# A change to a kernel

A Trainium2 kernel in raw Bass. Each change is traced through the code before it is run; then its result is given, and at the end why.

## The inputs

The reference program's inputs, by name, type and shape:

~~~text
x: float32 [64, 3, 96, 96]
cls_tok: float32 [1, 1, 192]
L0_tok_W: float32 [192, 768]
L0_tok_b: float32 [192]
L0_attn_W_Q: float32 [12, 192, 64]
L0_attn_b_Q: float32 [12, 64]
L0_attn_W_K: float32 [12, 192, 64]
L0_attn_b_K: float32 [12, 64]
L0_attn_W_V: float32 [12, 192, 64]
L0_attn_b_V: float32 [12, 64]
L0_attn_W_O: float32 [12, 64, 192]
L0_attn_b_O: float32 [192]
L0_ffn_gate_w: float32 [192, 8]
L0_ffn_gate_b: float32 [8]
L0_ffn_w1: float32 [8, 192, 768]
L0_ffn_b1: float32 [8, 768]
L0_ffn_w2: float32 [8, 768, 192]
L0_ffn_b2: float32 [8, 192]
~~~

## The kernel

This version passes the check below. Parts that the changes do not touch are left out, as marked.

~~~python
import concourse.bass as bass
from concourse import mybir
from contextlib import ExitStack
def vit_tower_kernel(nc, x, cls_tok, tok_w, tok_b, w_q, b_q, w_k, b_k, w_v, b_v, w_o, b_o,
                     gate_w, gate_b, w1, b1, w2, b2, out):
    fp32, bf16 = mybir.dt.float32, mybir.dt.bfloat16
    fp32r = mybir.dt.float32r
    i32, u32 = mybir.dt.int32, mybir.dt.uint32
    ALU = mybir.AluOpType
    ACT = mybir.ActivationFunctionType
    AX = mybir.AxisListType
    P = 128
    NI, C, IMG, _ = x.shape
    D, F_IN = tok_w.shape
    KER = 16
    STEP = IMG // KER
    T = STEP * STEP + 1
    H, _, DH = w_q.shape
    HD = H * DH
    E, _, F = w1.shape
    D1 = D - P
    KF = F_IN // P
    ROWS_A = P // NI
    GROUPS = STEP // ROWS_A
    TILES_A = GROUPS * STEP
    G3 = 3
    TT = G3 * T
    NT = -(-NI // G3)
    NIT = NT // 2
    NTOK = NI * T
    NPAD = NT * TT
    LAST = NTOK - (NT - 1) * TT
    HC = H // 2
    HB = 4
    NG = H // HB
    KH = F // P
    W2T = 2 * TT
    ROW = D + 2
    REGION = NTOK + P
    NTILE = (2 * NTOK - E) // P + E
    U = 4
    EPS = 1e-5
    CAUSAL = -1e5 * DH ** 0.5
    FAR = -1e30
    assert NTILE % U == 0 and NT % 2 == 0 and ROWS_A * NI == P
# ... lines 46 to 51 stand in the diff
    with ctx:
        def sb(name, shape, dt=fp32):
            return ctx.enter_context(nc.sbuf_tensor(name, shape, dt))
        def sem(name):
            return ctx.enter_context(nc.semaphore(name))
# ... lines 57 to 91 stand in the diff
        ld_bias, tables = sem("ld_bias"), sem("tables")
        ld_w, ld_w1, ld_w2 = sem("ld_w"), sem("ld_w1"), sem("ld_w2")
# ... lines 94 to 99 stand in the diff
            def sema(name):
                return ca.enter_context(nc.semaphore(name))
# ... lines 102 to 107 stand in the diff
            st = [sba(f"st{i}", [P, 6]) for i in range(3)]
            mv = [sba(f"mv{i}", [P, 2]) for i in range(3)]
            ve = [sba(f"ve{i}", [P, 1]) for i in range(3)]
            rs = [sba(f"rs{i}", [P, 1]) for i in range(3)]
            clsr = sba("clsr", [NI, D])
            clsn = sba("clsn", [NI, D])
            clsbo = sba("clsbo", [NI, D])
# ... lines 115 to 120 stand in the diff
            tr_done, emb_done, lt_done = sema("tr_done"), sema("emb_done"), sema("lt_done")
            px_act, px_dve = sema("px_act"), sema("px_dve")
            h_done, mv_done, rs_done, xn_done = sema("h_done"), sema("mv_done"), sema("rs_done"), sema("xn_done")
            xt_out, hbo_done, dve_link, pool_link = sema("xt_out"), sema("hbo_done"), sema("dve_link_a"), sema("pool_link_a")
# ... lines 125 to 130 stand in the diff
                def load_images(g):
                    for r in range(ROWS_A):
                        row0 = (g * ROWS_A + r) * KER
# ... lines 134 to 140 left out
                sp.dma_start(tokb[:, :], tok_b.rearrange("(a d) -> a d", a=1).partition_broadcast(P)).then_inc(ld_bias, 16)
                sp.dma_start(bo[:, :], b_o.rearrange("(a d) -> a d", a=1).partition_broadcast(P)).then_inc(ld_bias, 16)
                load_images(1)
                sp.wait_ge(xc_done, STEP)
                load_images(2)
                for g in range(GROUPS):
                    sp.wait_ge(hbo_done, STEP * (g + 1))
                    for r in range(ROWS_A):
                        t0 = 1 + (g * ROWS_A + r) * STEP
# ... lines 150 to 159 stand in the diff
            @block.scalar
            def _(act):
                for k in range(KF):
# ... lines 163 to 179 stand in the diff
                act.dma_start(gw1[D1:D1 + 1, :], gate_b.rearrange("(a e) -> a e", a=1)).then_inc(ld_small, 16)
                act.dma_start(b2s[:, :, :].rearrange("p e d -> p (e d)"),
                              b2.rearrange("(a e) d -> a (e d)", a=1).partition_broadcast(P)).then_inc(ld_small, 16)
                act.wait_ge(const_pool, 2)
                act.dma_start(acc[NTOK:NTOK + P, :], zrow[:, :]).then_inc(w_acc0, 16)
                for s in range(TILES_A + 3):
                    if s < TILES_A:
                        act.wait_ge(tr_done, s + 1)
                        if s >= 2:
                            act.wait_ge(emb_done, s - 1)
                        nc.scalar.copy(pxt[s % 2][:, 0:4, :], bank[2 * (s % 2)][:, :]).then_inc(px_act, 1)
# ... lines 191 to 208 stand in the diff
            def _(pool):
                pool.memset(ident[:, :], 0.0).then_inc(pool_link, 1)
                pool.wait_ge(pool_link, 1)
                pool.affine_select(out=ident[:, :], in_=ident[:, :], compare_op=ALU.not_equal, fill=1.0,
# ... lines 213 to 222 stand in the diff
                pool.wait_ge(pool_link, 3)
                m4 = maskf[:, :].rearrange("q (h k) -> q h k", h=HB)
                m5 = maskf[:, :].rearrange("q (h b k) -> q h b k", h=HB, b=G3)
                pool.affine_select(out=m4, in_=m4, compare_op=ALU.is_ge, fill=CAUSAL, base=0,
                                   pattern=[[0, HB], [-1, TT]], channel_multiplier=1).then_inc(pool_link, 1)
                pool.wait_ge(pool_link, 4)
                pool.affine_select(out=m5, in_=m5, compare_op=ALU.is_ge, fill=FAR, base=T - 1,
                                   pattern=[[0, HB], [T, G3], [0, T]], channel_multiplier=-1).then_inc(pool_link, 1)
# ... lines 231 to 245 left out
                for n in range(TILES_A):
                    g, pj = divmod(n, STEP)
# ... lines 248 to 255 left out
            def _(dve):
                links = [0]
                def link(ins):
                    links[0] += 1
                    ins.then_inc(dve_link, 1)
                    dve.wait_ge(dve_link, links[0])
                def gather(s):
                    g, pj = divmod(s, STEP)
# ... lines 264 to 267 left out
                    nc.vector.tensor_copy(xc[s % 2][:, :].rearrange("p (m k) -> p m k", k=KER),
                                          xin[g % 2].rearrange("p (m j k) -> p m j k", j=STEP, k=KER)[:, :, pj, :]
                                          ).then_inc(xc_done, 1)
                gather(0)
                gather(1)
# ... lines 273 to 279 stand in the diff
                        nc.vector.tensor_scalar(clsn[:, :], clsr[:, :], mv[2][0:NI, 0:1], rs[2][0:NI, 0:1],
                                                ALU.subtract, ALU.mult).then_inc(cls_xn, 1)
                        dve.wait_ge(const_pool, 6)
# ... lines 283 to 287 left out
                        nc.vector.tensor_scalar(slot0[:, :], iota8[:, :], float(REGION), None, ALU.mult).then_inc(const_dve, 1)
                        dve.wait_ge(ld_bias, 32)
                    if s < TILES_A:
                        dve.wait_ge(tr_done, s + 1)
                        if s >= 2:
                            dve.wait_ge(emb_done, s - 1)
# ... lines 294 to 301 stand in the diff
                        nc.vector.tensor_scalar(xn[n % 2][:, :], hraw[n % 2][:, :], mv[n % 2][:, 0:1], rs[n % 2][:, 0:1],
                                                ALU.subtract, ALU.mult).then_inc(xn_done, 1)
                    n = s - 1
                    if 0 <= n < TILES_A:
# ... lines 306 to 309 left out
                        nc.vector.tensor_tensor(hraw[n % 2][:, :], bank[4 + n % 2][:, 0:D], tokb[:, :], ALU.add).then_inc(h_done, 1)
# ... lines 311 to 314 left out
            def _(pe):
# ... lines 316 to 321 left out
                for s in range(TILES_A + 3):
                    if s < TILES_A:
# ... lines 324 to 327 left out
                        for k in range(KF):
                            last = nc.tensor.transpose(bank[2 * (s % 2) + k // 4][:, (k % 4) * P:(k % 4 + 1) * P],
# ... lines 330 to 336 left out
                    if 0 <= n < TILES_A:
# ... lines 338 to 341 left out
                        for k in range(KF):
                            last = nc.tensor.matmul(bank[4 + n % 2][:, 0:D], pxt[n % 2][:, k, :], wtok[:, k, :],
                                                    start=(k == 0), stop=(k == KF - 1))
                        last.then_inc(emb_done, 1)
                    n = s - 3
# ... lines 347 to 353 stand in the diff
        with ExitStack() as cb:
            def sbb(name, shape, dt=fp32):
# ... lines 356 to 362 stand in the diff
            mx = [sbb(f"mx{j}", [TT, H]) for j in range(2)]
            pt = [sbb(f"pt{g}", [TT, HB, TT]) for g in range(NG)]
            z = [sbb(f"z{j}", [TT, H, DH]) for j in range(2)]
# ... lines 366 to 389 left out
            padrow = sbb("padrow", [P, ROW])
            padid = sbb("padid", [P, 1], i32)
            cntf, cnti = sbb("cntf", [1, E]), sbb("cnti", [1, E], i32)
# ... lines 393 to 400 stand in the diff
            full = [semb(f"full{b}") for b in range(8)]
            free = [semb(f"free{b}") for b in range(8)]
            xs_ready, ones_done, row1_done = semb("xs_ready"), semb("ones_done"), semb("row1_done")
            even_done, scored, sub_done, exp_done = semb("even_done"), semb("scored"), semb("sub_done"), semb("exp_done")
            h2_done, mvb_done, rsb_done, xnb_done = semb("h2_done"), semb("mvb_done"), semb("rsb_done"), semb("xnb_done")
            mask_done, dl_done, el_done = semb("mask_done"), semb("dl_done"), semb("el_done")
            slot_done, row_done = semb("slot_done"), semb("row_done")
            scat = [semb(f"scat{j}") for j in range(2)]
            xr_free = [semb(f"xr_free{j}") for j in range(2)]
            settled = {e.engine: semb(f"settled{n}") for n, e in enumerate((nc.vector, nc.gpsimd))}
            hb_in = [semb(f"hb_in{j}") for j in range(2)]
            acc_w = [semb(f"acc_w{j}") for j in range(2)]
# ... lines 413 to 418 stand in the diff
            def head_of(g, n):
                return 2 * n + g if g < 2 else 2 * HB + n
# ... lines 421 to 426 left out
            def _(sp):
# ... lines 428 to 454 left out
                sp.dma_start(w1b[D1:D1 + 2, :, :].rearrange("a e f -> a (e f)"), b1_split[:, :]).then_inc(b1_in, 16)
                store_h2(NIT - 1, 0)
                store_h2(NIT - 1, 1, LAST)
# ... lines 458 to 475 stand in the diff
                    nc.gpsimd.tensor_scalar(veb[j][:, :], mvb[j][:, 1:2], EPS, None, ALU.add).then_inc(pool_linkb, 1)
                    pool.wait_ge(pool_linkb, i * 2 + (j + 1))
                    nc.gpsimd.tensor_tensor(rsb[j][:, :], veb[j][:, :], mhalf[0:TT, :], ALU.pow).then_inc(rsb_done, 1)
                def next_tokens(i):
                    pool.wait_ge(full[1], turn(i, PROJ_JOBS, PROJ_JOBS))
                    settle(pool)
                    copy_tokens(i + 1)
                def row_copies(i, j):
# ... lines 484 to 486 left out
                    for k in range(2):
                        last = nc.gpsimd.tensor_copy(xr[j][k][:, D + 1:D + 2], idtab[0:TT, bass.ds(i * 2 + j, 1)])
# ... lines 489 to 502 left out
                def body(i, tail=True, more=True):
                    if tail:
                        row_copies(i - 1, 0)
                        rstd(i - 1, 1)
                        row_copies(i - 1, 1)
                    if more:
                        next_tokens(i)
                    if tail:
                        for j in range(2):
                            send_rows(i - 1, j)
                    rstd(i, 0)
                    if tail:
                        rows_left(i - 1)
# ... lines 516 to 535 left out
            def _(act):
# ... lines 537 to 539 left out
                def qk_out(i, n):
# ... lines 541 to 553 left out
                def x2_out(i, k, j):
                    act.wait_ge(full[7], turn(i, TAIL_JOBS, k))
                    nc.scalar.copy(x2t0[j][:, :], bank[7][:, 0:TT])
                    nc.scalar.copy(x2t1[j][0:D1, :], bank[7][0:D1, TT:2 * TT]).then_inc(free[7], 1)
                def gate_exp(i, j):
                    act.wait_ge(dl_done, i * 2 + (j + 1))
                    nc.scalar.activation(el[j][:, 0:1], dl[j][:, :], ACT.Exp).then_inc(el_done, 1)
                def high_b(e):
# ... lines 562 to 568 stand in the diff
                    v_out(i, 0)
# ... lines 570 to 575 stand in the diff
                    pt_out(i, 6, 1, 1)
                    probs(i, 1)
                    fill(i + 1, 0)
                    pt_out(i, 6, 2, 2)
                    fill(i + 1, 1)
                    fill(i + 1, 2)
                    pt_out(i, 5, 4, 0)
                    pt_out(i, 6, 4, 1)
                    if tail:
                        gate_exp(i - 1, 1)
                    fill(i + 1, 3)
                    zt_out(i, 5, 5, 0, 0, 4)
                    pt_out(i, 5, 6, 2)
# ... lines 589 to 595 stand in the diff
                act.wait_ge(ones_done, 2)
                for n in range(HC):
                    qk_out(0, n)
                body(0, tail=False)
# ... lines 600 to 617 stand in the diff
                count = {"att": 0, "tail": 0}
# ... lines 619 to 622 left out
                def link_tail(i, ins):
                    count["tail"] += 1
                    ins.then_inc(tail_link, 1)
                    dve.wait_ge(tail_link, i * TAIL_LINKS + count["tail"])
                def sub_max(i, j):
                    dve.wait_ge(scored, i * 2 + (j + 1))
                    for g in range(NG):
                        sv = bank[2 + g][0:TT, 0:HB * TT].rearrange("q (h k) -> q h k", h=HB)
                        last = nc.vector.reduce_max(mx[j][:, g * HB:(g + 1) * HB], sv, AX.X)
                    link_att(i, last)
                    for g in range(NG):
                        sv = bank[2 + g][0:TT, 0:HB * TT].rearrange("q (h k) -> q h k", h=HB)
                        mb = mx[j][:, g * HB:(g + 1) * HB].rearrange("q (h o) -> q h o", o=1).to_broadcast([TT, HB, TT])
                        last = nc.vector.tensor_tensor(pr[j][:, g * HB:(g + 1) * HB, :], sv, mb, ALU.subtract)
# ... lines 637 to 661 left out
                def route(i, k, j):
# ... lines 663 to 670 left out
                    for n in range(2):
                        last = nc.vector.tensor_scalar(msk[j][:, n, :], iota8[0:TT, :], ixf[j][:, n:n + 1], None, ALU.is_equal)
                    link_tail(i, last)
                    nc.vector.tensor_tensor(mskb[j][:, :], msk[j][:, 0, :], msk[j][:, 1, :], ALU.add).then_inc(mask_done, 1)
                def slots(i, k, j):
# ... lines 676 to 678 left out
                    for n in range(2):
                        last = nc.vector.tensor_tensor_reduce(out=s8[j][:, 1 + n, :], in0=msk[j][:, n, :], in1=s8[j][:, 0, :],
# ... lines 681 to 691 left out
                def low_b(e):
                    dve.wait_ge(hib_done, e + 1)
                    w = w1bl[0:D1, e * F:(e + 1) * F]
                    nc.vector.tensor_tensor(w, w1b[0:D1, e, :], w1bh[0:D1, e * F:(e + 1) * F].bitcast(fp32), ALU.subtract)
                def low_a(e):
# ... lines 697 to 702 stand in the diff
                        norm(i - 1, 0)
                    sub_max(i, 0)
                    if tail:
                        o_out(i - 1, 5, 9, 1)
                        route(i - 1, 2, 0)
                        norm(i - 1, 1)
                    sub_max(i, 1)
                    if tail:
                        route(i - 1, 4, 1)
                    z_out(i, 5, 2, 0, 0)
                    z_out(i, 5, 3, 0, 1)
                    if tail:
                        slots(i - 1, 5, 0)
                    z_out(i, 6, 3, 0, 2)
                    if tail:
                        slots(i - 1, 6, 1)
                        weights(i - 1, 0)
# ... lines 720 to 734 stand in the diff
                    count["tables"] += 1
                    ins.then_inc(link_b, 1)
                    dve.wait_ge(link_b, count["tables"])
# ... lines 738 to 770 left out
                nc.vector.tensor_tensor(b1hl[:, 1, :].bitcast(fp32r), b1r[:, :], b1hl[:, 0, :], ALU.subtract).then_inc(b1_ready, 1)
                dve.wait_ge(iotas, 1)
                nc.vector.tensor_copy(tif[:, :], tii[:, :])
# ... lines 774 to 788 stand in the diff
                nc.vector.tensor_copy(padtab[:, :], slot0[0:1, :]).then_inc(tables, 1)
# ... lines 790 to 819 stand in the diff
                        mm(bank[2 + g][0:TT, 0:HB * TT], identb[:, :], mask[:, :], start=True, stop=True)
                    def head(g, n):
                        h = head_of(g, n)
                        rows = slice(DH * (h % 2), DH * (h % 2 + 1))
# ... lines 824 to 834 left out
                    for n in range(HB):
                        last = head(1, n)
                    last.then_inc(scored, 1)
                def pt_job(i, b, k, j, g):
                    pe.wait_ge(exp_done, i * 2 + (j + 1))
                    start(i, b, ROT_JOBS, k)
                    for n in range(HB):
                        last = nc.tensor.transpose(bank[b][0:TT, n * TT:(n + 1) * TT], pr[j][:, g * HB + n, :], ident[0:TT, 0:TT])
# ... lines 843 to 880 left out
                def body(i, tail=True, more=True):
# ... lines 882 to 930 left out
                        qk_proj(i + 1, 5)
# ... lines 932 to 938 stand in the diff
                for c in range(HC):
                    qk_proj(0, c)
                body(0, tail=False)
# ... lines 942 to 952 left out
        with ExitStack() as cc:
            def sbc(name, shape, dt=fp32):
# ... lines 955 to 961 stand in the diff
            xhl = [sbc(f"xhl{u}", [P, P], fp32r) for u in range(2)]
            xh1 = [sbc(f"xh1{u}", [D1 + 2, P], fp32r) for u in range(2)]
            hid = sbc("hid", [P, F])
            hidt = sbc("hidt", [P, KH, P])
            ysum = [sbc(f"ysum{u}", [P, D]) for u in range(2)]
# ... lines 967 to 973 stand in the diff
            y_full, y_added, y_scaled = semc("y_full"), semc("y_added"), semc("y_scaled")
            sent = [semc(f"sent{u}") for u in range(U)]
            added = semc("added")
            out_w = semc("out_w")
# ... lines 978 to 980 left out
            def _(sp):
# ... lines 982 to 989 stand in the diff
                        load_rows((i + 1) * U + u, u)
                sp.wait_ge(added, NTILE + U)
                sp.dma_start(out.rearrange("b t d -> (b t) d"), acc[0:NTOK, :]).then_inc(out_w, 16)
                sp.wait_ge(out_w, 16)
            @block.gpsimd
            def _(pool):
                pool.sem_inc(added, U)
# ... lines 997 to 1007 left out
            def _(act):
                def step(i, u):
                    t = i * U + u
                    act.wait_ge(h_full, t + 1)
                    for n in range(2):
                        last = nc.scalar.activation(hid[:, n * F // 2:(n + 1) * F // 2],
# ... lines 1014 to 1028 left out
                def body(i, more=True):
                    for u in range(U):
                        rest(i, u)
                        if u < U - 1:
                            step(i, u + 1)
                        elif more:
                            step(i + 1, 0)
                        scale(i, u)
# ... lines 1037 to 1040 left out
            def _(dve):
# ... lines 1042 to 1074 left out
                def body(i, more=True):
                    for u in range(U):
                        rest(i, u)
                        if u < U - 2:
                            rows_in(i, u + 2)
                        elif more:
                            rows_in(i + 1, u + 2 - U)
                        add_bias(i, u)
                with dve.Fori(0, NLOOP - 1) as i:
                    body(i)
                body(NLOOP - 1, more=False)
# ... lines 1086 to 1092 stand in the diff
                    pe.wait_ge(xt_ready, t + 1)
                    nc.tensor.transpose(bank[0][:, 0:P], xq[u][:, 0:P], ident[:, :])
                    nc.tensor.transpose(bank[0][0:D1, P:2 * P], xq[u][:, P:D], ident[:, :]).then_inc(xt_full, 1)
                def up(i, u, e):
# ... lines 1097 to 1099 left out
                    for n in range(2):
                        o = bank[1 + 2 * (u % 2) + n][:, 0:F // 2]
                        cols = bass.ds(e * F + n * F // 2, F // 2)
# ... lines 1103 to 1106 left out
                        last = mm(o, xh1[v][:, :], w1bl[:, cols], start=False, stop=True)
                    last.then_inc(h_full, 1)
                def transpose_hidden(i, u):
                    t = i * U + u
                    pe.wait_ge(gelu_done, t + 2)
                    for k in range(KH):
                        last = nc.tensor.transpose(bank[5 + k // 4][:, (k % 4) * P:(k % 4 + 1) * P],
# ... lines 1114 to 1116 left out
                def down(i, u, e):
# ... lines 1118 to 1121 left out
                    for k in range(KH):
                        last = mm(bank[7][:, 0:D], hidt[:, k, :], w2_f[:, bass.ds(e * (KH * D) + k * D, D)],
# ... lines 1124 to 1127 left out
                def body(i, more=True):
                    for u in range(U):
                        transpose_hidden(i, u)
                        if u < U - 2:
                            transpose_rows(i, u + 2)
                        elif more:
                            transpose_rows(i + 1, u + 2 - U)
                        if u < U - 1:
                            up(i, u + 1, expert(i * U + u + 1))
# ... lines 1137 to 1146 stand in the diff
_INS = ["x", "cls_tok", "L0_tok_W", "L0_tok_b", "L0_attn_W_Q", "L0_attn_b_Q", "L0_attn_W_K", "L0_attn_b_K",
        "L0_attn_W_V", "L0_attn_b_V", "L0_attn_W_O", "L0_attn_b_O", "L0_ffn_gate_w", "L0_ffn_gate_b",
        "L0_ffn_w1", "L0_ffn_b1", "L0_ffn_w2", "L0_ffn_b2"]
def kernel(**inputs):
# ... lines 1151 to 1160 left out
    tokens = (side // 16) ** 2 + 1
# ... lines 1162 to 1165 left out
~~~

## The check

Each version is built for the chip and then run in the instruction-level simulator with its race detector on. The run must end, and the outputs must be finite and agree with the reference within bounds. A version can fail by a data race, a semaphore race, a deadlock, NaN or inf, wrong values, a read of memory that it has not written, or a refusal by the build. The simulator fills memory that was never written with NaN and refuses most reads of bytes that still belong to an earlier tile.

## Change 1, to the kernel above

~~~diff
--- before.py
+++ after.py
@@ -46,6 +46,7 @@
     resid = nc.dram_tensor("resid", [NI, T, D], fp32).ap()
     resid_rows = resid.rearrange("b t d -> (b t) d")
     acc = nc.dram_tensor("acc", [NTOK + P, D], fp32).ap()
+    bqkv_split = nc.dram_tensor("bqkv_split", [2, 3 * HD], fp32).ap()
     b1_split = nc.dram_tensor("b1_split", [2, E * F], fp32).ap()
     queue = nc.dram_tensor("queue", [(E + 1) * REGION, ROW], fp32).ap()
     ctx = ExitStack()
@@ -57,35 +58,39 @@
         bank = [ctx.enter_context(nc.psum_tensor(f"bank{i}", [P, 512], fp32)) for i in range(8)]
         ident = sb("ident", [P, P])
         identb = sb("identb", [TT, TT], bf16)
-        maskf = sb("maskf", [TT, HB * TT])
         mask = sb("mask", [TT, HB * TT], bf16)
-        trif = sb("trif", [TT, TT])
         tri = sb("tri", [TT, TT], bf16)
         onesb = sb("onesb", [TT, P], bf16)
         mhalf = sb("mhalf", [P, 1])
         iota8 = sb("iota8", [P, E])
         idtab = sb("idtab", [P, NT])
-        front = sb("front", [P, E * F])
-        xt0, xt1 = front[:, 0:NPAD], front[0:D1 + 1, NPAD:2 * NPAD]
-        wtok = front[:, 2 * NPAD:2 * NPAD + KF * D].rearrange("p (k d) -> p k d", k=KF)
-        w1ah = front[:, :].bitcast(fp32r)
-        mid = sb("mid", [P, E * F])
-        wqk0 = mid[:, 0:2 * HD].rearrange("p (n d) -> p n d", n=2)
-        wqk1 = mid[0:D1 + 1, 2 * HD:4 * HD].rearrange("p (n d) -> p n d", n=2)
-        wv0, wv1 = mid[:, 4 * HD:5 * HD], mid[0:D1 + 1, 5 * HD:6 * HD]
-        tokb, bo = mid[:, 6 * HD:6 * HD + D], mid[:, 6 * HD + D:6 * HD + 2 * D]
-        w1bh = mid[:, :].bitcast(fp32r)
-        assert 2 * NPAD + KF * D <= E * F and 6 * HD + 2 * D <= E * F
+        tokens = sb("tokens", [P, 2 * E * F])
+        XHI, XLO, XHL, XH1 = range(4)
+        xparts = tokens[:, 0:4 * NPAD].rearrange("p (n t) -> p n t", n=4)
+        xp = tokens[:, :].bitcast(fp32r)[:, 0:4 * NPAD].rearrange("p (n t) -> p n t", n=4)
+        w1ah = tokens[:, :].bitcast(fp32r)[:, 0:E * F]
+        w1bh = tokens[:, :].bitcast(fp32r)[:, E * F:2 * E * F]
+        assert 4 * NPAD <= 2 * E * F
         wo = sb("wo", [P, HC, D])
         gw0, gw1 = sb("gw0", [P, E]), sb("gw1", [D1 + 1, E])
-        w1a, w1b = sb("w1a", [P, E, F]), sb("w1b", [P, E, F])
-        w1al = w1a[:, :, :].rearrange("p e f -> p (e f)").bitcast(fp32r)
-        w1bl = w1b[0:D1 + 2, :, :].rearrange("p e f -> p (e f)").bitcast(fp32r)
-        xw2 = sb("xw2", [P, 2 * C * KER * IMG])
-        xin = [xw2[:, g * C * KER * IMG:(g + 1) * C * KER * IMG] for g in range(2)]
-        w2s = xw2[:, 0:E * KH * D].rearrange("p (e k d) -> p e k d", e=E, k=KH)
+        w1s = sb("w1s", [P, 2 * E * F])
+        xin = [w1s[:, g * C * KER * IMG:(g + 1) * C * KER * IMG] for g in range(2)]
+        XE = 2 * C * KER * IMG
+        wtok = w1s[:, XE:XE + KF * D].rearrange("p (k d) -> p k d", k=KF)
+        tokb, bo = (w1s[:, XE + KF * D + n * D:XE + KF * D + (n + 1) * D] for n in range(2))
+        w1a = w1s[:, 0:E * F].rearrange("p (e f) -> p e f", e=E)
+        w1b = w1s[:, E * F:2 * E * F].rearrange("p (e f) -> p e f", e=E)
+        w1al = w1s[:, :].bitcast(fp32r)[:, 0:E * F]
+        w1bl = w1s[:, :].bitcast(fp32r)[0:D1 + 2, E * F:2 * E * F]
+        assert XE + KF * D + 2 * D <= 2 * E * F
+        WHI, WLO, WHH, WL1 = range(4)
+        with nc.sbuf_tensor("wp", [P, 4, 3 * HD], fp32r) as wp:
+            pass
+        w2s = sb("w2s", [P, E, KH, D])
+        assert 4 * 3 * HD <= E * KH * D
         b2s = sb("b2s", [P, E, D])
         slot0 = sb("slot0", [P, E])
+        xq = [sb(f"xq{u}", [P, ROW]) for u in range(U)]
         rowtab, exptab = sb("rowtab", [1, NTILE], i32), sb("exptab", [1, NTILE], i32)
         padtab = sb("padtab", [1, E], i32)
         ld_tokw, ld_small, ld_cls = sem("ld_tokw"), sem("ld_small"), sem("ld_cls")
@@ -94,6 +99,7 @@
         w_acc0 = sem("w_acc0")
         const_pool, const_dve = sem("const_pool"), sem("const_dve")
         N_W = 10
+        xq_in = [sem(f"xq_in{u}") for u in range(U)]
         with ExitStack() as ca:
             def sba(name, shape, dt=fp32):
                 return ca.enter_context(nc.sbuf_tensor(name, shape, dt))
@@ -102,6 +108,12 @@
             wraw0, wraw1 = sba("wraw0", [P, F_IN]), sba("wraw1", [D1, F_IN])
             pxt = [sba(f"pxt{i}", [P, KF, P]) for i in range(2)]
             xc = [sba(f"xc{i}", [P, F_IN]) for i in range(2)]
+            wraw = sba("wraw", [P, 2, 3 * HD])
+            maskf = sba("maskf", [TT, HB * TT])
+            trif = sba("trif", [TT, TT])
+            BW = 3 * HD // 96
+            braw = sba("braw", [96, BW])
+            bhl = sba("bhl", [96, 2, BW])
             hraw = [sba(f"hraw{i}", [P, D]) for i in range(2)]
             xn = [sba(f"xn{i}", [P, D]) for i in range(2)]
             hbo = [sba(f"hbo{i}", [P, STEP, D]) for i in range(2)]
@@ -115,6 +127,8 @@
             iotai = sba("iotai", [P, E], i32)
             idtabi = sba("idtabi", [P, NT], i32)
             zrow = sba("zrow", [P, D])
+            ld_bqkv, bhl_done, bhl_w, bhl_in = sema("ld_bqkv"), sema("bhl_done"), sema("bhl_w"), sema("bhl_in")
+            whi_done, xt_low = sema("whi_done"), sema("xt_low")
             x_in = [sema(f"x_in{i}") for i in range(2)]
             xc_done = sema("xc_done")
             wt_full, wt_out = sema("wt_full"), sema("wt_out")
@@ -125,6 +139,11 @@
             resid_w = [sema(f"resid_w{i}") for i in range(2)]
             cls_w, cls_mv, cls_rs, cls_xn, cls_full, cls_bo = (sema("cls_w"), sema("cls_mv"), sema("cls_rs"),
                                                                sema("cls_xn"), sema("cls_full"), sema("cls_bo"))
+            def columns(n, part, row0, row1):
+                g, pj = divmod(n, STEP)
+                t0 = 1 + g * ROWS_A * STEP + pj
+                dst = xp[row0:row1, part, 0:NTOK].rearrange("c (b t) -> c b t", t=T)
+                return dst[:, :, t0:t0 + STEP + 1:STEP].rearrange("c b r -> c r b")
             block = ca.enter_context(nc.Block())
             @block.sync
             def _(sp):
@@ -150,10 +169,16 @@
                         sp.dma_start(resid[:, t0:t0 + STEP, :].rearrange("b t d -> b (t d)"),
                                      hbo[g % 2][r * NI:(r + 1) * NI, :, :].rearrange("b t d -> b (t d)")
                                      ).then_inc(resid_w[g % 2], 16)
+                    if g == 1:
+                        sp.wait_ge(whi_done, 6)
+                        sp.wait_ge(bhl_done, 1)
+                        for n in range(2):
+                            sp.dma_start(bqkv_split[n, :].rearrange("(p k) -> p k", p=96), bhl[:, n, :]).then_inc(bhl_w, 16)
+                        sp.wait_ge(bhl_w, 32)
+                        sp.dma_start(wraw[D1:D1 + 2, 1, :], bqkv_split[:, :]).then_inc(bhl_in, 16)
                 sp.wait_ge(cls_bo, 1)
                 sp.dma_start(resid[:, 0, :], clsbo[:, :]).then_inc(cls_w, 16)
-                sp.wait_ge(xc_done, TILES_A)
-                sp.dma_start(w2s, w2.rearrange("e (k p) d -> p e k d", p=P)).then_inc(ld_w2, 16)
+                sp.wait_ge(bhl_in, 16)
                 sp.wait_ge(cls_w, 16)
                 sp.wait_ge(resid_w[0], 64)
                 sp.wait_ge(resid_w[1], 32)
@@ -163,17 +188,16 @@
                     act.wait_ge(wt_full, k + 1)
                     nc.scalar.copy(wtok[:, k, :], bank[k][:, 0:D]).then_inc(wt_out, 1)
                 act.wait_ge(x_in[0], 32)
-                for n, (w, b) in enumerate([(w_q, b_q), (w_k, b_k)]):
-                    act.dma_start(wqk0[:, n, :].rearrange("c (h e) -> c h e", h=H),
+                for n, b in enumerate((b_q, b_k, b_v)):
+                    act.dma_start(braw[32 * n:32 * (n + 1), :],
+                                  b.rearrange("h e -> (h e)").rearrange("(p k) -> p k", p=32)).then_inc(ld_bqkv, 16)
+                for n, w in enumerate((w_q, w_k, w_v)):
+                    cols = slice(n * HD, (n + 1) * HD)
+                    act.dma_start(wraw[:, 0, cols].rearrange("c (h e) -> c h e", h=H),
                                   w[:, 0:P, :].rearrange("h c e -> c h e")).then_inc(ld_w, 16)
-                    act.dma_start(wqk1[0:D1, n, :].rearrange("c (h e) -> c h e", h=H),
-                                  w[:, P:D, :].rearrange("h c e -> c h e")).then_inc(ld_w, 16)
-                    act.dma_start(wqk1[D1:D1 + 1, n, :], b.rearrange("(a h) e -> a (h e)", a=1)).then_inc(ld_w, 16)
-                act.dma_start(wv0[:, :].rearrange("c (h e) -> c h e", h=H),
-                              w_v[:, 0:P, :].rearrange("h c e -> c h e")).then_inc(ld_w, 16)
-                act.dma_start(wv1[0:D1, :].rearrange("c (h e) -> c h e", h=H),
-                              w_v[:, P:D, :].rearrange("h c e -> c h e")).then_inc(ld_w, 16)
-                act.dma_start(wv1[D1:D1 + 1, :], b_v.rearrange("(a h) e -> a (h e)", a=1)).then_inc(ld_w, 16)
+                    for r in range(2):
+                        act.dma_start(wraw[r * D1:(r + 1) * D1, 1, cols].rearrange("c (h e) -> c h e", h=H),
+                                      w[:, P:D, :].rearrange("h c e -> c h e")).then_inc(ld_w, 16)
                 act.dma_start(wo[:, :, :], w_o.rearrange("(c a) e d -> (a e) c d", a=2)).then_inc(ld_w, 16)
                 act.dma_start(gw0[:, :], gate_w[0:P, :]).then_inc(ld_small, 16)
                 act.dma_start(gw1[0:D1, :], gate_w[P:D, :]).then_inc(ld_small, 16)
@@ -191,18 +215,25 @@
                     if s == 2:
                         act.wait_ge(cls_full, 1)
                         act.wait_ge(const_pool, 5)
-                        nc.scalar.copy(xt0[:, 0:NTOK].rearrange("c (b t) -> c b t", t=T)[:, :, 0], bank[7][:, 0:NI])
-                        nc.scalar.copy(xt1[0:D1, 0:NTOK].rearrange("c (b t) -> c b t", t=T)[:, :, 0],
-                                       bank[7][0:D1, P:P + NI]).then_inc(xt_out, 1)
+                        for part, rows, off in ((XHI, P, 0), (XH1, D1, P), (XHL, D1, P)):
+                            last = nc.scalar.copy(xp[0:rows, part, 0:NTOK].rearrange("c (b t) -> c b t", t=T)[:, :, 0],
+                                                  bank[7][0:rows, off:off + NI])
+                        last.then_inc(xt_out, 1)
+                    if s == TILES_A:
+                        act.wait_ge(bhl_in, 16)
+                        nc.scalar.copy(wp[D1:D1 + 2, WL1, :], wraw[D1:D1 + 2, 1, :])
+                    m = s - 8
+                    if 0 <= m < 6:
+                        act.wait_ge(ld_w, 16 * N_W)
+                        cols = slice(m % 3 * HD, (m % 3 + 1) * HD)
+                        nc.scalar.copy(wp[:, (WHI, WHH)[m // 3], cols], wraw[:, m // 3, cols]).then_inc(whi_done, 1)
                     n = s - 3
                     if n >= 0:
                         g, pj = divmod(n, STEP)
                         act.wait_ge(lt_done, n + 1)
-                        for xt, rows, off in ((xt0, P, 0), (xt1, D1, P)):
-                            dst = xt[0:rows, 0:NTOK].rearrange("c (b t) -> c b t", t=T)
-                            t0 = 1 + g * ROWS_A * STEP + pj
-                            dst = dst[:, :, t0:t0 + STEP + 1:STEP].rearrange("c b r -> c r b")
-                            last = nc.scalar.copy(dst, bank[6 + n % 2][0:rows, off:off + P].rearrange("c (r b) -> c r b", r=ROWS_A))
+                        for part, rows, off in ((XHI, P, 0), (XH1, D1, P), (XHL, D1, P)):
+                            last = nc.scalar.copy(columns(n, part, 0, rows),
+                                                  bank[6 + n % 2][0:rows, off:off + P].rearrange("c (r b) -> c r b", r=ROWS_A))
                         last.then_inc(xt_out, 1)
                 act.wait_ge(w_acc0, 16)
             @block.gpsimd
@@ -213,10 +244,10 @@
                                    base=0, pattern=[[-1, P]], channel_multiplier=1).then_inc(const_pool, 1)
                 pool.memset(mhalf[:, :], -0.5)
                 pool.memset(zrow[:, :], 0.0).then_inc(const_pool, 1)
-                pool.memset(xt0[:, NTOK:NPAD], 0.0).then_inc(const_pool, 1)
-                pool.memset(xt1[0:D1, NTOK:NPAD], 0.0).then_inc(const_pool, 1)
+                pool.memset(xparts[:, 0:XH1, NTOK:NPAD], 0.0).then_inc(const_pool, 1)
+                pool.memset(xparts[0:D1, XH1, NTOK:NPAD], 0.0).then_inc(const_pool, 1)
                 pool.wait_ge(const_pool, 4)
-                pool.memset(xt1[D1:D1 + 1, :], 1.0).then_inc(const_pool, 1)
+                pool.memset(xparts[D1:P, XH1, :], 1.0).then_inc(const_pool, 1)
                 pool.wait_ge(const_pool, 5)
                 pool.memset(maskf[:, :], 0.0).then_inc(pool_link, 1)
                 pool.memset(trif[:, :], 1.0).then_inc(pool_link, 1)
@@ -273,7 +304,31 @@
                 dve.wait_ge(ld_cls, 16)
                 link(nc.vector.bn_stats(st[2][0:NI, :], clsr[:, :]))
                 nc.vector.bn_aggr(mv[2][0:NI, :], st[2][0:NI, :]).then_inc(cls_mv, 1)
-                for s in range(TILES_A + 2):
+                def low_tokens(n):
+                    dve.wait_ge(xt_out, n + 2)
+                    src = bank[6 + n % 2]
+                    nc.vector.tensor_tensor(columns(n, XLO, 0, P), src[:, 0:P].rearrange("c (r b) -> c r b", r=ROWS_A),
+                                            columns(n, XHI, 0, P).bitcast(fp32), ALU.subtract)
+                    nc.vector.tensor_tensor(columns(n, XHL, D1, P), src[0:D1, P:2 * P].rearrange("c (r b) -> c r b", r=ROWS_A),
+                                            columns(n, XH1, 0, D1).bitcast(fp32), ALU.subtract).then_inc(xt_low, 1)
+                for s in range(TILES_A + 4):
+                    if s == 3:
+                        dve.wait_ge(xt_out, 1)
+                        cls = xp[:, :, 0:NTOK].rearrange("c n (b t) -> c n b t", t=T)[:, :, :, 0]
+                        nc.vector.tensor_tensor(cls[:, XLO, :], bank[7][:, 0:NI], cls[:, XHI, :].bitcast(fp32), ALU.subtract)
+                        nc.vector.tensor_tensor(cls[D1:P, XHL, :], bank[7][0:D1, P:P + NI],
+                                                cls[0:D1, XH1, :].bitcast(fp32), ALU.subtract).then_inc(xt_low, 1)
+                    if s == 8:
+                        dve.wait_ge(ld_bqkv, 48)
+                        link(nc.vector.tensor_copy(bhl[:, 0, :].bitcast(fp32r), braw[:, :]))
+                        nc.vector.tensor_tensor(bhl[:, 1, :].bitcast(fp32r), braw[:, :], bhl[:, 0, :], ALU.subtract).then_inc(bhl_done, 1)
+                    m = s - 9
+                    if 0 <= m < 6:
+                        dve.wait_ge(whi_done, m + 1)
+                        cols = slice(m % 3 * HD, (m % 3 + 1) * HD)
+                        rows = (P, D1)[m // 3]
+                        nc.vector.tensor_tensor(wp[0:rows, (WLO, WL1)[m // 3], cols], wraw[0:rows, m // 3, cols],
+                                                wp[0:rows, (WHI, WHH)[m // 3], cols].bitcast(fp32), ALU.subtract)
                     if s == 1:
                         dve.wait_ge(cls_rs, 1)
                         dve.wait_ge(cls_mv, 1)
@@ -294,8 +349,10 @@
                         nc.vector.tensor_copy(pxt[s % 2][:, 4:KF, :], bank[2 * (s % 2) + 1][:, 0:(KF - 4) * P]).then_inc(px_dve, 1)
                         if s + 2 < TILES_A:
                             gather(s + 2)
+                    if s >= 4:
+                        low_tokens(s - 4)
                     n = s - 2
-                    if n >= 0:
+                    if 0 <= n < TILES_A:
                         dve.wait_ge(rs_done, n + 1)
                         if n >= 2:
                             dve.wait_ge(lt_done, n - 1)
@@ -347,7 +404,7 @@
                     if n >= 0:
                         pe.wait_ge(xn_done, n + 1)
                         if n >= 1:
-                            pe.wait_ge(xt_out, n)
+                            pe.wait_ge(xt_low, n)
                         nc.tensor.transpose(bank[6 + n % 2][:, 0:P], xn[n % 2][:, 0:P], ident[:, :])
                         nc.tensor.transpose(bank[6 + n % 2][0:D1, P:2 * P], xn[n % 2][:, P:D], ident[:, :]).then_inc(lt_done, 1)
         PROJ_JOBS, ROT_JOBS, TAIL_JOBS = 5, 9, 6
@@ -356,7 +413,7 @@
                 return cb.enter_context(nc.sbuf_tensor(name, shape, dt))
             def semb(name):
                 return cb.enter_context(nc.semaphore(name))
-            xs0, xs1 = sbb("xs0", [P, W2T]), sbb("xs1", [D1 + 1, W2T])
+            xs = sbb("xs", [P, 4, W2T], fp32r)
             qk = sbb("qk", [P, HC, 2, W2T])
             vs = [sbb(f"vs{j}", [TT, H, DH + 1]) for j in range(2)]
             pr = [sbb(f"pr{j}", [TT, H, TT]) for j in range(2)]
@@ -393,8 +450,8 @@
             tilef = sbb("tilef", [1, E])
             cum = [sbb(f"cum{n}", [1, E]) for n in range(4)]
             tii, tif = sbb("tii", [1, NTILE], i32), sbb("tif", [1, NTILE])
-            cmp = sbb("cmp", [1, NTILE, E])
-            cmpt = sbb("cmpt", [1, NTILE, E])
+            cmp, cmpt = (pr[j][0:1, :, :].rearrange("a h k -> a (h k)")[:, 0:NTILE * E].rearrange("a (t e) -> a t e", e=E)
+                         for j in range(2))
             et, before = sbb("et", [1, NTILE]), sbb("before", [1, NTILE])
             used = sbb("used", [1, NTILE])
             rowf = sbb("rowf", [1, NTILE])
@@ -413,6 +470,7 @@
             att_link, tail_link, pool_linkb = semb("att_link"), semb("tail_link"), semb("pool_link_b")
             ld_b1, b1_ready, b1_w, b1_in = semb("ld_b1"), semb("b1_ready"), semb("b1_w"), semb("b1_in")
             iotas, pads, pad_w, link_b = semb("iotas"), semb("pads"), semb("pad_w"), semb("link_b")
+            pad_w2 = semb("pad_w2")
             hia_done, hib_done = semb("hia_done"), semb("hib_done")
             def settle(engine):
                 engine.sem_inc(settled[engine.engine], 1)
@@ -458,18 +516,24 @@
                 sp.wait_ge(pads, 1)
                 sp.dma_start(queue[E * REGION:E * REGION + P, :], padrow[:, :]).then_inc(pad_w, 16)
                 sp.wait_ge(tables, 1)
-                for e in range(E):
+                for e in range(E // 2):
                     row = sp.value_load(padtab[0:1, e:e + 1], min_val=e * REGION, max_val=e * REGION + NTOK)
                     sp.dma_start(queue[bass.ds(row, P), :], padrow[:, :]).then_inc(pad_w, 16)
-                sp.wait_ge(pad_w, 16 * (E + 1))
+                sp.wait_ge(pad_w, 16 * (E // 2 + 1))
+                sp.wait_ge(pad_w2, 16 * (E // 2))
+                sp.wait_ge(tables, 2)
+                for j in range(2):
+                    sp.wait_ge(scat[j], 32 * NIT)
+                for u in range(U):
+                    row = sp.value_load(rowtab[0:1, u:u + 1], min_val=0, max_val=E * REGION)
+                    sp.dma_start(xq[u][:, :], queue[bass.ds(row, P), :]).then_inc(xq_in[u], 16)
                 sp.wait_ge(b1_in, 16)
                 for j in range(2):
                     sp.wait_ge(acc_w[j], 16 * NIT + 1)
             @block.gpsimd
             def _(pool):
                 def copy_tokens(i):
-                    nc.gpsimd.tensor_copy(xs0[:, :], xt0[:, bass.ds(i * W2T, W2T)])
-                    nc.gpsimd.tensor_copy(xs1[:, :], xt1[:, bass.ds(i * W2T, W2T)]).then_inc(xs_ready, 1)
+                    nc.gpsimd.tensor_copy(xs[:, :, :], xp[:, :, bass.ds(i * W2T, W2T)]).then_inc(xs_ready, 1)
                 def rstd(i, j):
                     pool.wait_ge(mvb_done, i * 2 + (j + 1))
                     settle(pool)
@@ -562,7 +626,7 @@
                     nc.scalar.copy(w1bh[:, e * F:(e + 1) * F], w1b[:, e, :]).then_inc(hib_done, 1)
                 def high_a(e):
                     nc.scalar.copy(w1ah[:, e * F:(e + 1) * F], w1a[:, e, :]).then_inc(hia_done, 1)
-                def body(i, tail=True, fill=qk_out):
+                def body(i, tail=True, fill=qk_out, then=lambda n: None):
                     if tail:
                         x2_out(i - 1, 1, 0)
                     probs(i, 0)
@@ -570,6 +634,7 @@
                     if tail:
                         gate_exp(i - 1, 0)
                     v_out(i, 1)
+                    then(0)
                     if tail:
                         x2_out(i - 1, 3, 1)
                     pt_out(i, 5, 1, 0)
@@ -589,7 +654,9 @@
                     fill(i + 1, 4)
                     zt_out(i, 6, 6, 0, 4, 2)
                     fill(i + 1, 5)
+                    then(1)
                     zt_out(i, 6, 8, 1, 0, 4)
+                    then(2)
                     zt_out(i, 6, 9, 1, 4, 2)
                 for b in range(2):
                     act.sem_inc(free[b], 1)
@@ -600,18 +667,30 @@
                 with act.Fori(1, NIT - 1) as i:
                     body(i)
                 act.wait_ge(ld_w1, 48)
-                body(NIT - 1, fill=lambda i, n: high_b(n))
-                high_b(6)
-                high_b(7)
+                def then(n):
+                    if n == 0:
+                        act.dma_start(w2s[:, :, :, :], w2.rearrange("e (k p) d -> p e k d", p=P)).then_inc(ld_w2, 16)
+                    elif n == 1:
+                        high_b(6)
+                        high_b(7)
+                        high_a(0)
+                    else:
+                        for e in range(1, 5):
+                            high_a(e)
+                body(NIT - 1, fill=lambda i, n: high_b(n), then=then)
                 x2_out(NIT - 1, 1, 0)
-                high_a(0)
+                high_a(5)
+                high_a(6)
                 x2_out(NIT - 1, 3, 1)
                 gate_exp(NIT - 1, 0)
-                high_a(1)
-                high_a(2)
+                high_a(7)
                 gate_exp(NIT - 1, 1)
-                for e in range(3, E):
-                    high_a(e)
+                act.wait_ge(pads, 1)
+                act.wait_ge(tables, 1)
+                for e in range(E // 2, E):
+                    row = act.value_load(padtab[0:1, e:e + 1], min_val=e * REGION, max_val=e * REGION + NTOK)
+                    act.dma_start(queue[bass.ds(row, P), :], padrow[:, :]).then_inc(pad_w2, 16)
+                act.wait_ge(pad_w2, 16 * (E // 2))
             @block.vector
             def _(dve):
                 ATT_LINKS, TAIL_LINKS = 8, 16
@@ -697,6 +776,9 @@
                     dve.wait_ge(hia_done, e + 1)
                     w = w1al[:, e * F:(e + 1) * F]
                     nc.vector.tensor_tensor(w, w1a[:, e, :], w1ah[:, e * F:(e + 1) * F].bitcast(fp32), ALU.subtract)
+                def low_parts(n0, n1):
+                    for n in range(n0, n1):
+                        (low_b if n < E else low_a)(n % E)
                 def body(i, tail=True, low=None):
                     count["att"] = count["tail"] = 0
                     if tail:
@@ -720,15 +802,16 @@
                         weights(i - 1, 1)
                         assert count["tail"] == TAIL_LINKS
                     if low:
-                        low(0)
-                        low(1)
+                        low(0, 2)
                     z_out(i, 6, 5, 1, 0)
                     if low:
-                        low(2)
+                        low(2, 3)
                     z_out(i, 5, 7, 1, 1)
+                    if low:
+                        low(3, 4)
                     z_out(i, 6, 7, 1, 2)
                     if low:
-                        low(3)
+                        low(4, 8)
                     o_out(i, 5, 8, 0)
                     assert count["att"] == ATT_LINKS
                 def link(ins):
@@ -774,15 +857,15 @@
                 body(0, tail=False)
                 with dve.Fori(1, NIT - 1) as i:
                     body(i)
-                body(NIT - 1, low=low_b)
+                body(NIT - 1, low=low_parts)
                 last_tail = NIT - 1
                 count["tail"] = 0
                 norm(last_tail, 0)
-                low_b(4)
+                low_parts(8, 11)
                 o_out(last_tail, 5, 9, 1)
                 route(last_tail, 2, 0)
                 norm(last_tail, 1)
-                low_b(5)
+                low_parts(11, 12)
                 route(last_tail, 4, 1)
                 slots(last_tail, 5, 0)
                 slots(last_tail, 6, 1)
@@ -790,30 +873,34 @@
                 weights(last_tail, 0)
                 weights(last_tail, 1)
                 tables_out()
-                low_b(6)
-                low_b(7)
-                for e in range(E):
-                    low_a(e)
+                low_parts(12, 16)
             @block.tensor
             def _(pe):
                 mm = nc.tensor.matmul
                 def start(i, b, jobs, k):
                     pe.wait_ge(free[b], turn(i, jobs, k))
+                def mm_parts(o, w, x, x_stationary):
+                    steps = ((WHI, XHI, P), (WLO, XHI, P), (WHI, XLO, P), (WHH, XHL, P), (WL1, XH1, D1 + 2))
+                    for n, (wn, xn_, rows) in enumerate(steps):
+                        pair = (w(wn, rows), x(xn_, rows))
+                        last = mm(o, *(pair[::-1] if x_stationary else pair), start=(n == 0), stop=(n == len(steps) - 1))
+                    return last
                 def qk_proj(i, c):
                     b, k = c % 2, c // 2 + 1
                     start(i, b, PROJ_JOBS, k)
                     for n in range(2):
                         o = bank[b][:, n * W2T:(n + 1) * W2T]
-                        mm(o, wqk0[:, n, c * P:(c + 1) * P], xt0[:, bass.ds(i * W2T, W2T)], start=True, stop=False)
-                        last = mm(o, wqk1[:, n, c * P:(c + 1) * P], xt1[:, bass.ds(i * W2T, W2T)], start=False, stop=True)
+                        cols = slice(n * HD + c * P, n * HD + (c + 1) * P)
+                        last = mm_parts(o, lambda part, rows: wp[0:rows, part, cols],
+                                        lambda part, rows: xp[0:rows, part, bass.ds(i * W2T, W2T)], False)
                     last.then_inc(full[b], 1)
                 def v_proj(i, j):
                     for b in range(2):
                         start(i, b, PROJ_JOBS, 4 + j)
                         o = bank[b][0:TT, 0:HD // 2]
-                        cols = slice(b * HD // 2, (b + 1) * HD // 2)
-                        mm(o, xs0[:, j * TT:(j + 1) * TT], wv0[:, cols], start=True, stop=False)
-                        mm(o, xs1[:, j * TT:(j + 1) * TT], wv1[:, cols], start=False, stop=True).then_inc(full[b], 1)
+                        cols = slice(2 * HD + b * HD // 2, 2 * HD + (b + 1) * HD // 2)
+                        mm_parts(o, lambda part, rows: wp[0:rows, part, cols],
+                                 lambda part, rows: xs[0:rows, part, j * TT:(j + 1) * TT], True).then_inc(full[b], 1)
                 def scores(i, j):
                     pe.wait_ge(sub_done, i * 2 + (j + 1))
                     for g in range(NG):
@@ -932,7 +1019,6 @@
                     zt_job(i, 6, 8, 1, 0, 4, [(6, 5), (5, 7)])
                     o_job(i, 5, 8, 0, [(5, 5), (6, 6)])
                     zt_job(i, 6, 9, 1, 4, 2, [(6, 7)])
-                pe.wait_ge(ld_w, 16 * N_W)
                 pe.wait_ge(ld_small, 16 * 4)
                 pe.wait_ge(ones_done, 2)
                 pe.wait_ge(row1_done, 2)
@@ -955,7 +1041,6 @@
                 return cc.enter_context(nc.sbuf_tensor(name, shape, dt))
             def semc(name):
                 return cc.enter_context(nc.semaphore(name))
-            xq = [sbc(f"xq{u}", [P, ROW]) for u in range(U)]
             idx = [sbc(f"idx{u}", [P, 1], u32) for u in range(U)]
             xh0 = [sbc(f"xh0{u}", [P, P], fp32r) for u in range(2)]
             xl0 = [sbc(f"xl0{u}", [P, P], fp32r) for u in range(2)]
@@ -967,7 +1052,6 @@
             yout = [sbc(f"yout{u}", [P, D]) for u in range(U)]
             settled = semc("settled_c")
             link_c = semc("link_c")
-            xq_in = [semc(f"xq_in{u}") for u in range(U)]
             xt_full, xt_ready = semc("xt_full"), semc("xt_ready")
             h_full, gelu_done = semc("h_full"), semc("gelu_done")
             ht_full, ht_dve, ht_act = semc("ht_full"), semc("ht_dve"), semc("ht_act")
@@ -982,8 +1066,6 @@
                 def load_rows(t, u):
                     row = sp.value_load(rowtab[0:1, bass.ds(t, 1)], min_val=0, max_val=E * REGION)
                     sp.dma_start(xq[u][:, :], queue[bass.ds(row, P), :]).then_inc(xq_in[u], 16)
-                for u in range(U):
-                    load_rows(u, u)
                 with sp.Fori(0, NLOOP - 1) as i:
                     for u in range(U):
                         sp.wait_ge(y_scaled, i * U + (u + 3))
@@ -1086,7 +1168,7 @@
             @block.tensor
             def _(pe):
                 mm = nc.tensor.matmul
-                w2_f = w2s.rearrange("p e k d -> p (e k d)")
+                w2_f = w2s[:, :, :, :].rearrange("p e k d -> p (e k d)")
                 def transpose_rows(i, u):
                     t = i * U + u
                     pe.wait_ge(xq_in[u], i * 16 + 16)
@@ -1137,10 +1219,10 @@
                         elif more:
                             up(i + 1, 0, expert((i + 1) * U))
                         down(i, u, expert(i * U + u))
-                pe.wait_ge(ld_w2, 16)
                 transpose_rows(0, 0)
                 transpose_rows(0, 1)
                 up(0, 0, expert(0))
+                pe.wait_ge(ld_w2, 16)
                 with pe.Fori(0, NLOOP - 1) as i:
                     body(i)
                 body(NLOOP - 1, more=False)
~~~

### Trace

1. Hunks in order.
   - DRAM `bqkv_split` is added. `front`, `mid`, `w1a`, `w1b` and `xw2` become `tokens`, `w1s` and `w2s`. `wp` is opened and closed just before `w2s`, so it lies under it.
   - `xq` and `xq_in` become persistent. `maskf` and `trif` move to phase A, which gains `wraw`, `braw`, `bhl` and six semaphores.
   - SP splits the bias through DRAM. ACT loads `wraw` and makes rounded high parts. DVE makes low parts and increments `xt_low`. PE waits on `xt_low` instead of `xt_out`.
   - Phase B: `xs` has four parts, `cmp`/`cmpt` lie in `pr`, half the pads go to ACT with `pad_w2`, SP preloads `xq`, and the w2 load and high/low copies move.
   - PE uses five-term `mm_parts`. In phase C the preload leaves and the `ld_w2` wait moves.

2. Sizes. The waits of 64 and 32 on `resid_w` give GROUPS=3, ROWS_A=2, NI=64, STEP=6, T=37, TILES_A=18, NTOK=2368, TT=111, NT=22, NIT=11, NPAD=2442. The shapes fit D=192, D1=64, H=12, DH=64, HD=768, E=8, F=768, KF=KH=6, NTILE=44. Asserts: 4·2442=9768 ≤ 12288; 9216+1152+384=10752 ≤ 12288; 4·2304=9216 ≤ 9216. All hold.

3. Does phase A still fit? The large buffers total 33792 words before and after. Persistent tensors sum to about 151.7 kB. Phase A sums to about 55.0 kB: 18432 for `wraw`, 18432 for `wraw0/1`, `pxt` and `xc`, 9216 for `hbo`, the rest small. The total of about 206.7 kB lies under the 208 KiB (212992 bytes) that the Trainium skill's SBUF page gives as usable. Phase B changes by +884 +1776 −2816, so it shrinks.

4. Is every byte of `xp` written before a read? ACT writes XHI rows 0:128, XH1 rows 0:64 and XHL rows 0:64; DVE writes XLO and XHL rows 64:128. `columns` takes t0 and t0+6; the last, t0=30, has slice end 37=T. Token 0 is the cls copy. Columns 2368:2442 are memset for parts 0–2 and XH1 rows 0:64, and XH1 rows 64:128 are ones. The whole block that `copy_tokens` reads is filled.

5. `wp`: WHI and WHH cover 128 rows, WLO 128, WL1 rows 0:64 from DVE and 64:66 from `nc.scalar.copy(wp[D1:D1 + 2, WL1, :]...)`. The last term reads `D1 + 2` rows only. The sum is Whi·Xhi + Wlo·Xhi + Whi·Xlo on the first 128 features; WHH against stacked XHL gives the two high terms on the other 64, and WL1 with XH1 adds Wlo·Xhi and both bias parts. The algebra is right.

6. Bias path. `ld_bqkv` reaches 48 from three loads. The second `bhl` operation follows `link`. SP waits for `whi_done` 6 before overwriting `wraw` rows 64:66, which ACT reads at m=3..5; DVE reads rows 0:64 there. `bhl_w` 32 precedes the DRAM read and `bhl_in` 16 precedes ACT's copy at s=18. SP stands at g==1 until ACT's s=13, but `load_images(2)` is already issued, so ACT does not need SP.

7. Banks 6 and 7. `xt_out` is 1 after cls and n+2 after tile n; `low_tokens(n)` waits n+2. `xt_low` counts the same way. PE at n waits `xt_low` n, meaning tile n−2 is done; n=1 waits for cls in bank 7. ACT and DVE therefore never read one bank together, which the PSUM page would make a collision.

8. Does this form a cycle? At DVE s=4, `low_tokens(0)` needs ACT s=3, hence PE s=3: `xn` 0 from DVE s=2 and no earlier low. In the middle, s=10: xt_out 8 needs ACT s=9, PE n=6, xn 6 (DVE s=8) and xt_low 6 (DVE s=8). The last, s=21, needs xt_out 19 = 1+18. Weight lows at s=9..14 need ACT s−1. No cycle appears.

9. Are the DVE operands legal? In0 is PSUM and in1 SBUF, both from partition 0, with output from 64 over 64 rows. The weight lows start both SBUF inputs at 0, so the two-quadrant hazard of the VectorE page does not arise. Only one input is PSUM.

10. Can w2 land on `wp` too early? The DMA in `then(0)` follows `v_out(i, 1)`, whose wait is for the last `v_proj` matmuls. For NIT−1, `more=False` leaves no further projection. Matmuls finish in order. `high_b` also follows that point, and `xs` had been copied before `v_proj`, so writes over XHL/XH1 and later XHI/XLO are ordered. Phase C reads `w2s` only in `down`, after `pe.wait_ge(ld_w2, 16)`.

11. The high/low interleave. DVE lows need hib 2, 3, 4, then 8. ACT gives 0–3 before `zt_out(i, 5, 5,...)`, and 6 and 7 in `then(1)`, before `zt_out(i, 6, 8,...)`. Reaching `then(1)` needs bank 6 job 6, which follows `z_out(i, 6, 5, 1, 0)`, which needs hib 2 only. The tail asks for hia 3 and 4 with five already made by `then(2)`; the last lows need hia 8, after `gate_exp(NIT−1, 0)`, fed by `route` earlier on DVE. This closes.

12. `cmp` in `pr`: 44·8=352 ≤ 1332. Its uses appear to sit in `tables_out`, after the last `z_out`, which waits on PE matmuls issued after the transposes that read `pr`. The body of `tables_out` is left out.

13. Pads and preload. SP writes experts 0–3 plus the E·REGION block: `pad_w` 80. ACT writes 4–7: `pad_w2` 64. Regions are disjoint. `scat` at 32·11 fits two sends of 16 per i and j. `tables` 2 needs an increment in left-out lines; only the first is printed. `xq_in[u]` is 16 for i=0 as PE expects; later trips still add 16.

14. `w1s` now lies over `xin`, `wtok`, `tokb` and `bo`. The w1 load is in unprinted lines; the printed phase A lines show none, and a load after the block end is safe.

15. fp32r matmuls: both operands are fp32r. `v_proj` has 111 stationary columns, from an odd element for j=1. The Trainium skill does not say that this is refused; element alignment holds at 4 bytes. Ones and zeros come from an fp32 memset on `xparts`, exact values. Using `wp` after its context closed is ordinary address aliasing in the printed lines.

16. No printed line shows a certain fault. The riskiest new access is the w2 DMA over `wp`, closed by `v_out(i, 1)` before `then(0)`. Remaining doubt lies with the second `tables` increment, the unseen w1 load and the odd fp32r stationary. The forecast is a pass.

Verdict before the run: it passes the check (chance of passing: 72 in 100).

### Result

The version passed the check.

## Why change 1 passed

A near version was refused by the build:

~~~text
AssertionError: ran out of SBUF while allocating tensor zrow (dt.float32[128, 192]); need 768B, have 296B (base=229048, top=229344)
  line 1239, in kernel: vit_tower_kernel(nc, *args, out)
  line 127, in vit_tower_kernel: zrow = sba("zrow", [P, D])
  line 101, in sba: return ca.enter_context(nc.sbuf_tensor(name, shape, dt))
~~~

From that version to this one (the hunks that bear on the fault; 4 others are left out):

~~~diff
--- before.py
+++ after.py
@@ -76,13 +76,17 @@
         w1s = sb("w1s", [P, 2 * E * F])
         xin = [w1s[:, g * C * KER * IMG:(g + 1) * C * KER * IMG] for g in range(2)]
+        XE = 2 * C * KER * IMG
+        wtok = w1s[:, XE:XE + KF * D].rearrange("p (k d) -> p k d", k=KF)
+        tokb, bo = (w1s[:, XE + KF * D + n * D:XE + KF * D + (n + 1) * D] for n in range(2))
         w1a = w1s[:, 0:E * F].rearrange("p (e f) -> p e f", e=E)
         w1b = w1s[:, E * F:2 * E * F].rearrange("p (e f) -> p e f", e=E)
         w1al = w1s[:, :].bitcast(fp32r)[:, 0:E * F]
         w1bl = w1s[:, :].bitcast(fp32r)[0:D1 + 2, E * F:2 * E * F]
-        assert 2 * C * KER * IMG <= 2 * E * F
-        weights_b = sb("weights_b", [P, max(4 * 3 * HD, E * KH * D)])
+        assert XE + KF * D + 2 * D <= 2 * E * F
         WHI, WLO, WHH, WL1 = range(4)
-        wp = weights_b[:, :].bitcast(fp32r)[:, 0:4 * 3 * HD].rearrange("p (n d) -> p n d", n=4)
-        w2s = weights_b[:, 0:E * KH * D].rearrange("p (e k d) -> p e k d", e=E, k=KH)
+        with nc.sbuf_tensor("wp", [P, 4, 3 * HD], fp32r) as wp:
+            pass
+        w2s = sb("w2s", [P, E, KH, D])
+        assert 4 * 3 * HD <= E * KH * D
         b2s = sb("b2s", [P, E, D])
         slot0 = sb("slot0", [P, E])
@@ -106,6 +110,4 @@
             xc = [sba(f"xc{i}", [P, F_IN]) for i in range(2)]
             wraw = sba("wraw", [P, 2, 3 * HD])
-            wtok = sba("wtok", [P, KF, D])
-            tokb, bo = sba("tokb", [P, D]), sba("bo", [P, D])
             maskf = sba("maskf", [TT, HB * TT])
             trif = sba("trif", [TT, TT])
~~~

The likeliest break was SBUF space in phase A. The rule comes from the message: a tensor must end at or below top 229344. In the near version `zrow` needed 768 bytes at base 229048 and had 296, so it was 472 short.

That version gave `wtok`, `tokb` and `bo` their own phase A tensors: 6·192·4 = 4608 bytes plus 2·768 = 1536, together 6144. The passing version puts them in the spare end of `w1s`: `wtok = w1s[:, XE:XE + KF * D]` and the `tokb, bo` line. They end at word 10752 of 12288, which `assert XE + KF * D + 2 * D <= 2 * E * F` guards.

Taking 6144 from the base gives 222904; `zrow` then ends at about 223,670 and about 5,670 bytes stay free. `zrow` is the last SBUF tensor printed in phase A. `weights_b` held 9216 words, as `w2s` does, so replacing it saves nothing.

The near version stopped while being built, so none of its instructions was run. The passing version routes the bias through `wraw`; `sp.wait_ge(whi_done, 6)` keeps that write behind ACT's high copies, and `act.wait_ge(bhl_in, 16)` precedes the rounding copy.

On a chip. No chip run of this version is shown, and a pass in the simulator leaves that open.

The trace in hindsight. The forecast was right. Step 3 decided the space question, and its parts recount: 151728 persistent plus 54972 for phase A is 206700 bytes. The message implies about 5,670 bytes free, against about 6,130 by that sum. The sum is coarse: with the near version's 6144 added it gives 212844, about 208 KiB, yet that version was refused with 472 bytes missing. Padding likely explains the gap.

Step 10 rested on the unprinted `v_out` and PE body, step 12 on `tables_out`, step 13 on the second `tables` increment, and step 14 on the w1 load. The pass settles, for the check only, that `tables` reaches 2, that the w1 load is ordered, and that the 111-column fp32r stationary operand is accepted.

To carry over. When a change moves buffers between lifetimes and the SBUF total comes near the limit, count the last tensor of the fullest phase with padding, since a raw sum can fit where the allocator refuses. Then check that every buffer laid over another is dead before the new owner writes.
